# A change to a kernel

A Trainium2 kernel in Tile for eight cores. Each change is traced through the code before it is run; then its result is given, and at the end why.

## The inputs

From the reference program:

~~~python
kernel_name = 'mk_sandwich_d2_jaxref_r8_72d48a'
~~~

The reference program's inputs, by name, type and shape, before any split over the cores:

~~~text
L0_attn_x: bfloat16 [8, 512, 128]
L0_attn_ln1_w: bfloat16 [6, 128]
L0_attn_ln1_b: bfloat16 [6, 128]
L0_attn_wq: bfloat16 [6, 128, 128]
L0_attn_wk: bfloat16 [6, 128, 128]
L0_attn_wv: bfloat16 [6, 128, 128]
L0_attn_wo: bfloat16 [6, 128, 128]
L0_attn_bo: bfloat16 [6, 128]
L0_attn_ln2_w: bfloat16 [6, 128]
L0_attn_ln2_b: bfloat16 [6, 128]
L0_attn_w1: bfloat16 [6, 128, 512]
L0_attn_w2: bfloat16 [6, 512, 128]
L0_ffn_W_fc: bfloat16 [512, 128]
L0_ffn_W_proj: bfloat16 [128, 512]
L1_attn_Win: bfloat16 [128, 128]
L1_attn_bin_: bfloat16 [128]
L1_attn_A_log: bfloat16 [128, 64]
L1_attn_B: bfloat16 [128, 64]
L1_attn_C: bfloat16 [128, 64]
L1_attn_Dp: bfloat16 [128]
L1_attn_dt: bfloat16 [128]
L1_attn_Wout: bfloat16 [128, 128]
L1_attn_bout: bfloat16 [128]
L1_ffn_W_r: bfloat16 [128, 128]
L1_ffn_W_k: bfloat16 [128, 128]
L1_ffn_W_v: bfloat16 [128, 128]
L1_ffn_mu_r: bfloat16 [128]
L1_ffn_mu_k: bfloat16 [128]
~~~

## The kernel

This version passes the check below.

~~~python
import math
import numpy as np
import ml_dtypes
import concourse.bass as bass
import concourse.tile as tile
from concourse import mybir
F = mybir.ActivationFunctionType
A = mybir.AluOpType
AX = mybir.AxisListType
BF = mybir.dt.bfloat16
F32 = mybir.dt.float32
F32R = mybir.dt.float32r
DEPTH = 6
NLIM, QLIM = 1.0, 0.1
GROUP = [list(range(8))]
SH = ("core_a", "core_b", "hbm")
def input_shard_spec():
    return {
        "L0_attn_x": (SH, None, None),
        "L1_attn_A_log": (SH, None),
        "L1_attn_B": (SH, None),
        "L1_attn_C": (SH, None),
        "L1_attn_Dp": (SH,),
        "L1_attn_dt": (SH,),
    }
def _spike_thresholds():
    def count(y):
        m, c = 0.0, 0
        for _ in range(5):
            m = 0.9 * m + y - (1.0 if m > 1.0 else 0.0)
            c += m > 1.0
        return c
    th = []
    for k in range(1, 6):
        lo, hi = 0.0, 4.0
        for _ in range(80):
            mid = 0.5 * (lo + hi)
            lo, hi = (lo, mid) if count(mid) >= k else (mid, hi)
        th.append(hi)
    return th
def _consts():
    bf = ml_dtypes.bfloat16
    eye = np.eye(128, dtype=np.float32)
    cen = eye - 1.0 / 128
    blk = np.kron(np.eye(8), np.ones((16, 16))).astype(np.float32)
    small = np.concatenate([eye, cen, blk, 0.5 * cen, np.kron(np.eye(8), np.ones((16, 1)))], axis=1).astype(bf)
    p = np.arange(128)
    f = np.arange(512)
    l = 4 * p[:, None] + np.arange(4)[None, :]
    th = 2 * np.pi * (f + 0.25) / 512
    ang = l[:, :, None] * th[None, None, :]
    fwd = np.stack([np.cos(ang), np.sin(ang)], axis=1).reshape(128, 2 * 4 * 512).astype(bf)
    fp = (np.arange(4)[None, :] * 128 + p[:, None])
    lc = 4 * (np.arange(512) % 128) + np.arange(512) // 128
    ang2 = (2 * np.pi * (fp + 0.25) / 512)[:, :, None] * lc[None, None, :]
    inv = (np.stack([np.cos(ang2), np.sin(ang2)], axis=1) / 512).reshape(128, 2 * 4 * 512).astype(bf)
    return small, fwd, inv
def kernel(tc, ins, outs):
    nc = tc.nc
    small_np, fwd_np, inv_np = _consts()
    small_d = nc.inline_tensor(small_np, name="c_small")
    fwd_d = nc.inline_tensor(fwd_np, name="c_fwd")
    inv_d = nc.inline_tensor(inv_np, name="c_inv")
    TH = _spike_thresholds()
    H2 = range(2)
    with (
        tc.sbuf_pool(name="cst", bufs=1) as cst,
        tc.sbuf_pool(name="wrk", bufs=2) as wrk,
        tc.psum_pool(name="ps", bufs=1) as ps,
        nc.allow_low_precision(reason="bf16 branches"),
        nc.allow_non_contiguous_dma("weights"),
    ):
        V, S, G, T = nc.vector, nc.scalar, nc.gpsimd, nc.tensor
        def mm(out, lhsT, rhs, start=True, stop=True, **k):
            return T.matmul(out, lhsT, rhs, start=start, stop=stop, skip_group_check=True, **k)
        def bank(name, dt=F32, w=512):
            return ps.tile([128, w], dt, name=name, tag="w", bufs=5)
        def bgbank(name, dt=F32, w=512):
            return ps.tile([128, w], dt, name=name, tag="bg", bufs=1)
        def flat(ap):
            return ap.rearrange("p a b -> p (a b)")
        S.preload_act_table_set("natural_log_exp_and_others")
        def D(out, in_):
            nc.sync.dma_start(out=out, in_=in_)
        x0 = cst.tile([128, 4, 128], BF, name="x0")
        D(x0[:], ins["L0_attn_x"][0].rearrange("(p t) c -> p t c", t=4))
        small = cst.tile([128, 520], BF, name="small")
        D(small[:], small_d[:, :])
        I, C, BLK, CH, HB = small[:, 0:128], small[:, 128:256], small[:, 256:384], small[:, 384:512], small[:, 512:520]
        rowsA = cst.tile([12, 128], BF, name="rowsA")
        rowsB = cst.tile([22, 128], BF, name="rowsB")
        wqkv = cst.tile([128, 6, 3, 128], BF, name="wqkv")
        wo2 = cst.tile([128, 6, 5, 128], BF, name="wo2")
        w1 = cst.tile([128, 6, 512], BF, name="w1")
        L = lambda n: ins["L0_attn_" + n]
        D(rowsA[0:6, :], L("ln1_w")[:, :])
        for j, n in enumerate(("wq", "wk", "wv")):
            D(wqkv[:, 0, j, :], L(n)[0])
        D(rowsA[6:12, :], L("ln1_b")[:, :])
        D(rowsB[0:6, :], L("ln2_w")[:, :])
        D(rowsB[6:12, :], L("ln2_b")[:, :])
        D(rowsB[12:18, :], L("bo")[:, :])
        D(wo2[:, 0, 0, :], L("wo")[0])
        D(w1[:, 0, :], L("w1")[0])
        D(wo2[:, 0, 1:5, :], L("w2")[0].rearrange("(b f) c -> f b c", b=4))
        for k, n in enumerate(("L1_attn_bout", "L1_ffn_mu_r", "L1_ffn_mu_k", "L1_attn_bin_")):
            D(rowsB[18 + k:19 + k, :], ins[n][:].unsqueeze(0))
        for j, n in enumerate(("wq", "wk", "wv")):
            D(wqkv[:, 1:6, j, :], L(n)[1:6].rearrange("i p c -> p i c"))
        D(wo2[:, 1:6, 0, :], L("wo")[1:6].rearrange("i p c -> p i c"))
        D(w1[:, 1:6, :], L("w1")[1:6].rearrange("i p c -> p i c"))
        for i in range(1, DEPTH):
            D(wo2[:, i, 1:5, :], L("w2")[i].rearrange("(b f) c -> f b c", b=4))
        binr = cst.tile([1, 128], BF, name="binr")
        D(binr[:], ins["L1_attn_bin_"][:].unsqueeze(0))
        dpr = cst.tile([1, 16], BF, name="dpr")
        D(dpr[:], ins["L1_attn_Dp"][:].unsqueeze(0))
        ssm = cst.tile([8, 3, 2, 64], BF, name="ssm")
        for k, n in enumerate(("A_log", "B", "C")):
            D(ssm[:, k], ins["L1_attn_" + n].rearrange("(h d) n -> d h n", h=2))
        dtt = cst.tile([8, 2], BF, name="dtt")
        D(dtt[:], ins["L1_attn_dt"][:].rearrange("(h d) -> d h", h=2))
        fcw = cst.tile([128, 4, 128], BF, name="fcw")
        D(fcw[:], ins["L0_ffn_W_fc"].rearrange("(b f) c -> f b c", b=4))
        pjw = cst.tile([128, 512], BF, name="pjw")
        D(pjw[:], ins["L0_ffn_W_proj"][:, :])
        sq5 = cst.tile([128, 5, 128], BF, name="sq5")
        for k, n in enumerate(("L1_attn_Win", "L1_attn_Wout", "L1_ffn_W_r", "L1_ffn_W_k", "L1_ffn_W_v")):
            D(sq5[:, k], ins[n][:, :])
        fwd = cst.tile([128, 2, 4, 512], BF, name="fwd")
        D(fwd[:].rearrange("p a b c -> p (a b c)"), fwd_d[:, :])
        inv = cst.tile([128, 2, 4, 512], BF, name="inv")
        D(inv[:].rearrange("p a b c -> p (a b c)"), inv_d[:, :])
        def const(name, v, dt=F32, w=1):
            t = cst.tile([128, w], dt, name=name)
            V.memset(t[:], v)
            return t
        eps = const("eps", 1e-5)
        eps25 = const("eps25", 25e-5)
        eps4 = const("eps4", 4e-5)
        oc = const("oc", 1.0 / 128, BF)
        o1 = const("o1", 1.0, BF, 128)
        nth = cst.tile([128, 5], F32, name="nth")
        for k in range(5):
            V.memset(nth[:, k:k + 1], -float(TH[k]))
        bs = cst.tile([128, 4, 6], F32, name="bs")
        mv = cst.tile([128, 4, 2], F32, name="mv")
        lv0 = cst.tile([128, 4], F32, name="lv0")
        rs0 = cst.tile([128, 4], F32, name="rs0")
        h0 = cst.tile([128, 4, 128], F32R, name="h0")
        for h in H2:
            sl = slice(2 * h, 2 * h + 2)
            for t in (2 * h, 2 * h + 1):
                V.bn_stats(bs[:, t, :], x0[:, t, :])
            for t in (2 * h, 2 * h + 1):
                V.bn_aggr(mv[:, t, :], bs[:, t, :])
            S.activation(lv0[:, sl], mv[:, sl, 1], F.Ln, bias=eps[:, 0:1])
            S.activation(rs0[:, sl], lv0[:, sl], F.Exp, scale=-0.5)
        Ir = cst.tile([128, 128], F32R, name="Ir")
        V.tensor_copy(Ir[:], I)
        for t in range(4):
            V.tensor_scalar(h0[:, t, :], x0[:, t, :], mv[:, t, 0:1], rs0[:, t:t + 1], op0=A.subtract, op1=A.mult)
        Z = [ps.tile([128, 512], F32, name=f"Z{h}", tag="Z", bufs=2) for h in H2]
        def enter():
            for h in H2:
                for t in range(2):
                    mm(Z[h][:, t * 128:t * 128 + 128], h0[:, 2 * h + t, :], Ir[:], start=t == 0)
        enter()
        ZA = [z[:, 0:256] for z in Z]
        def columns(rows, n, name):
            p = bgbank(name + "_p", BF, 1024)
            T.transpose(p[:, 0:n], rows[:], I[0:n, 0:n])
            v = cst.tile([128, n], F32, name=name)
            V.tensor_copy(v[:], p[:, 0:n])
            b = cst.tile([128, n], BF, name=name + "b")
            V.tensor_copy(b[:], p[:, 0:n])
            return v, b
        vA, vAb = columns(rowsA, 12, "vA")
        def ln(h, src, cb=None, out=None, fine=False, e=eps):
            cp = wrk.tile([128, 256], F32 if fine else BF, name="cp", tag=f"cp{h}{fine}")
            sq = wrk.tile([128, 256], BF, name="sq", tag=f"sq{h}")
            def copy():
                if cb is None:
                    V.tensor_copy(cp[:], src)
                else:
                    V.tensor_scalar(cp[:], src, cb, None, op0=A.add)
            if True:
                S.activation(sq[:], src, F.Square, bias=0.0 if cb is None else cb)
                copy()
            else:
                copy()
                V.tensor_tensor(sq[:], cp[:], cp[:], op=A.mult)
            r = bank("lnr")
            for t in range(2):
                mm(r[:, 256 + t:257 + t], sq[:, t * 128:t * 128 + 128], oc[:])
            spare = bank("spare")
            for _ in range(6):
                mm(spare[:, 0:128], I, sq[:, 0:128])
            lv = wrk.tile([128, 2], F32, name="lv", tag=f"lv{h}")
            S.activation(lv[:], r[:, 256:258], F.Ln, bias=e[:, 0:1])
            rs = wrk.tile([128, 2], F32R if fine else BF, name="rs", tag=f"rs{h}{fine}")
            S.activation(rs[:], lv[:], F.Exp, scale=-0.5)
            for t in range(2):
                mm(r[:, t * 128:t * 128 + 128], rs[:, t:t + 1].to_broadcast([128, 128]), Ir[:] if fine else I)
            if out is None:
                out = wrk.tile([128, 256], F32R if fine else BF, name="xn", tag=f"xn{h}{fine}")[:]
            a, b = cp[:], r[:, 0:256]
            if len(out.shape) == 3:
                a, b = (v.rearrange("p (a b) -> p a b", a=2) for v in (a, b))
            V.tensor_tensor(out, a, b, op=A.mult)
            return out
        If = cst.tile([128, 128], F32, name="If")
        G.tensor_copy(If[:], I)
        bqs = cst.tile([128, 6, 4], F32, name="bqs")
        def prep_a(i):
            wf = cst.tile([128, 3, 128], BF, name=f"wf{i}")
            E = V if i == 0 else G
            E.tensor_scalar(flat(wf[:]), flat(wqkv[:, i]), vA[:, i:i + 1], 1.0, op0=A.mult, op1=A.mult)
            pb = bgbank("pq")
            mm(pb[:, 0:1], wqkv[:, i, 0, :], vAb[:, 6 + i:7 + i])
            mm(pb[:, 1:2], wqkv[:, i, 2, :], vAb[:, 6 + i:7 + i])
            sqw = wrk.tile([128, 256], BF, name="sqw")
            G.tensor_tensor(sqw[:], flat(wf[:])[:, 0:256], flat(wf[:])[:, 0:256], op=A.mult)
            bq = bqs[:, i, :]
            V.tensor_copy(bq[:, 0:2], pb[:, 0:2])
            return dict(wf=wf, bq=bq, sqw=sqw)
        def prep_b(i, d, cb):
            E = V if i == 0 else G
            l2w, l2b, bo = vBs[0][:, i:i + 1], vBs[1][:, 6 + i:7 + i], vBs[1][:, 12 + i:13 + i]
            woc = cst.tile([128, 5, 128], BF, name=f"woc{i}")
            smm = wrk.tile([128, 5], F32, name="smm")
            if i == 0:
                sm = wrk.tile([128, 5], F32, name="sm")
                V.tensor_reduce(sm[:], wo2[:, i], axis=AX.X, op=A.add)
                V.tensor_scalar(smm[:], sm[:], 1.0 / 128, None, op0=A.mult)
                V.tensor_tensor(woc[:], wo2[:, i], smm[:].unsqueeze(2).to_broadcast([128, 5, 128]), op=A.subtract)
            else:
                tr = wrk.tile([128, 5, 128], F32, name="tr")
                src, k, at = wo2[:, i], 64, 0
                while k >= 1:
                    dst = tr[:, :, at:at + k]
                    G.tensor_tensor(dst, src[:, :, 0:k], src[:, :, k:2 * k], op=A.add)
                    src, at, k = dst, at + k, k // 2
                G.tensor_scalar(smm[:].unsqueeze(2), src, 1.0 / 128, 1.0, op0=A.mult, op1=A.mult)
                G.tensor_tensor(woc[:], wo2[:, i], smm[:].unsqueeze(2).to_broadcast([128, 5, 128]), op=A.subtract)
            w1f = cst.tile([128, 512], BF, name=f"w1f{i}")
            E.tensor_scalar(w1f[:], w1[:, i], l2w, 0.99, op0=A.mult, op1=A.mult)
            pb = bgbank("pb")
            for k in range(2):
                mm(pb[:, 10 + k:11 + k], d["sqw"][:, k * 128:k * 128 + 128], o1[:, 0:1])
            V.tensor_copy(d["bq"][:, 2:4], pb[:, 10:12])
            for b in range(4):
                mm(pb[:, b:b + 1], w1[:, i, b * 128:b * 128 + 128], l2b)
            b1 = cst.tile([128, 4], F32, name=f"b1{i}")
            V.tensor_scalar(b1[:], pb[:, 0:4], 0.99, None, op0=A.mult)
            bb = wrk.tile([128, 5], BF, name="bb")
            V.tensor_copy(bb[:, 0:4], pb[:, 0:4])
            V.tensor_copy(bb[:, 4:5], d["bq"][:, 1:2])
            mm(pb[:, 8:9], woc[:, 0, :], bb[:, 4:5], stop=False)
            mm(pb[:, 8:9], C, bo, start=False)
            for b in range(4):
                mm(pb[:, 9:10], woc[:, 1 + b, :], bb[:, b:b + 1], start=b == 0, stop=b == 3)
            cbs = cst.tile([128, 2], F32, name=f"cbs{i}")
            if cb is None:
                V.tensor_copy(cbs[:, 0:1], pb[:, 8:9])
            else:
                V.tensor_tensor(cbs[:, 0:1], pb[:, 8:9], cb, op=A.add)
            V.scalar_tensor_tensor(cbs[:, 1:2], pb[:, 9:10], 0.01, cbs[:, 0:1], op0=A.mult, op1=A.add)
            pt = bgbank("pt", BF, 1024)
            for b in range(4):
                T.transpose(pt[:, b * 128:b * 128 + 128], w1[:, i, b * 128:b * 128 + 128], I)
            w1t = wrk.tile([128, 512], BF, name="w1t")
            S.activation(w1t[:], pt[:, 0:512], F.Copy)
            pl = bgbank("pl")
            for b in range(4):
                mm(pl[:, 0:128], w1t[:, b * 128:b * 128 + 128], woc[:, 1 + b, :], start=b == 0, stop=b == 3)
            lin = cst.tile([128, 128], BF, name=f"lin{i}")
            V.tensor_scalar(lin[:], pl[:, 0:128], l2w, 0.01, op0=A.mult, op1=A.mult)
            d.update(w1f=w1f, woc=woc, b1=b1, lin=lin, ca=cbs[:, 0:1], cf=cbs[:, 1:2])
        P = [prep_a(0)]
        vs = [cst.tile([128, 2, 128], BF, name=f"vs{h}") for h in H2]
        vBs = []
        def layer(i, safe=False, between=None):
            d = P[i]
            wf = d["wf"]
            cb = P[i - 1]["cf"] if i else None
            kq, vp, ek, eq = [], [], [], []
            xs = [ln(h, ZA[h], cb) for h in H2]
            if safe:
                km = wrk.tile([128, 3], F32, name="km")
                for h in H2:
                    kT = bank("kT")
                    mm(kT[:, 0:256], wf[:, 1, :], xs[h])
                    V.tensor_reduce(km[:, h:h + 1], kT[:, 0:256], axis=AX.X, op=A.max, negate=True)
                V.tensor_tensor(km[:, 2:3], km[:, 0:1], km[:, 1:2], op=A.min)
                dk = wrk.tile([128, 128], BF, name="dk")
                V.tensor_scalar(dk[:], I, km[:, 2:3], None, op0=A.mult)
                dq = wrk.tile([128, 128], BF, name="dq")
                V.tensor_scalar(dq[:], I, d["bq"][:, 0:1], None, op0=A.mult)
            for h in H2:
                x = xs[h]
                q, v = bank("kq"), bank("vp")
                kq.append(q), vp.append(v)
                e1 = wrk.tile([128, 256], BF, name="eq", tag=f"eq{h}")
                e2 = wrk.tile([128, 256], BF, name="ek", tag=f"ek{h}")
                eq.append(e1), ek.append(e2)
                def qside():
                    mm(q[:, 256:512], wf[:, 0, :], x, start=h == 0)
                    if safe:
                        qt = bank("qt")
                        for t in range(2):
                            mm(qt[:, t * 128:t * 128 + 128], x[:, t * 128:t * 128 + 128], wf[:, 0, :], start=t == 0)
                            mm(qt[:, t * 128:t * 128 + 128], o1[:], dq[:], start=False)
                        nm = wrk.tile([128, 16], F32, name="nm")
                        V.tensor_reduce(nm[:], qt[:, 0:256].rearrange("p (a b) -> p a b", b=16), axis=AX.X, op=A.max, negate=True)
                        nme = wrk.tile([128, 16, 16], BF, name="nme")
                        V.tensor_copy(nme[:], nm[:].unsqueeze(2).to_broadcast([128, 16, 16]))
                        for t in range(2):
                            mm(q[:, 256 + t * 128:384 + t * 128], flat(nme[:, 8 * t:8 * t + 8, :]), I, start=False)
                    return lambda: S.activation(e1[:], q[:, 256:512], F.Exp, bias=d["bq"][:, 0:1])
                def kside():
                    for t in range(2):
                        mm(q[:, t * 128:t * 128 + 128], x[:, t * 128:t * 128 + 128], wf[:, 1, :], start=h == 1 and t == 0)
                        if safe:
                            mm(q[:, t * 128:t * 128 + 128], o1[:], dk[:], start=False)
                    return lambda: S.activation(e2[:], q[:, 0:256], F.Exp)
                order = (qside, kside) if h == 0 else (kside, qside)
                acts = [f() for f in order]
                for a in acts:
                    a()
                for t in range(2):
                    mm(v[:, t * 128:t * 128 + 128], x[:, t * 128:t * 128 + 128], wf[:, 2, :], start=t == 0)
                V.tensor_copy(flat(vs[h][:]), v[:, 0:256])
            if between is not None:
                between()
            cx = bank("cx")
            for h in H2:
                for t in range(2):
                    mm(cx[:, 0:128], vs[h][:, t, :], ek[h][:, t * 128:t * 128 + 128], start=h == 0 and t == 0)
            for h in H2:
                for t in range(2):
                    mm(cx[:, 128:129], ek[h][:, t * 128:t * 128 + 128], o1[:, 0:1], start=False)
            cm = wrk.tile([128, 128], BF, name="cm")
            V.tensor_tensor(cm[:], cx[:, 0:128], BLK, op=A.mult)
            rk = wrk.tile([128, 1], F32, name="rk")
            V.reciprocal(rk[:], cx[:, 128:129])
            mm(cx[:, 256:384], cm[:], d["woc"][:, 0, :], start=False)
            M = wrk.tile([128, 128], BF, name="M")
            V.tensor_scalar(M[:], cx[:, 256:384], rk[:, 0:1], 1.0, op0=A.mult, op1=A.mult)
            for h in H2:
                for t in range(2):
                    mm(vp[h][:, 256 + 8 * t:264 + 8 * t], eq[h][:, t * 128:t * 128 + 128], HB, start=t == 0)
                r_ = wrk.tile([128, 16], F32, name="rq", tag=f"rq{h}")
                V.reciprocal(r_[:], vp[h][:, 256:272])
                x_ = wrk.tile([128, 16, 16], BF, name="rse", tag=f"rse{h}")
                V.tensor_copy(x_[:], r_[:].unsqueeze(2).to_broadcast([128, 16, 16]))
                for t in range(2):
                    mm(vp[h][:, t * 128:t * 128 + 128], flat(x_[:, 8 * t:8 * t + 8, :]), I, start=False)
                n_ = wrk.tile([128, 256], BF, name="qn", tag=f"qn{h}")
                V.tensor_tensor(n_[:], eq[h][:], vp[h][:, 0:256], op=A.mult)
                mm(ZA[h], M[:], n_[:], start=False)
            xs = [ln(h, ZA[h], d["ca"]) for h in H2]
            for h in H2:
                x = xs[h]
                hss = []
                for b in range(4):
                    hp = bank("hp")
                    mm(hp[:, 0:256], d["w1f"][:, b * 128:b * 128 + 128], x)
                    hs = wrk.tile([128, 256], BF, name="hs", tag=f"hs{h}", bufs=4)
                    if b == 1 or (b == 3 and h == 0):
                        V.tensor_scalar(hs[:], hp[:, 0:256], d["b1"][:, b:b + 1], 0.0, op0=A.add, op1=A.max)
                    else:
                        S.activation(hs[:], hp[:, 0:256], F.Relu, bias=d["b1"][:, b:b + 1])
                    hss.append(hs)
                mm(ZA[h], d["lin"][:], x, start=False)
                for b in range(4):
                    mm(ZA[h], d["woc"][:, 1 + b, :], hss[b][:], start=False)
        def first():
            vBs.extend(columns(rowsB, 22, "vB"))
            prep_b(0, P[0], None)
        for i in range(DEPTH):
            layer(i, between=first if i == 0 else None)
            if i + 1 < DEPTH:
                P.append(prep_a(i + 1))
                prep_b(i + 1, P[i + 1], P[i]["cf"])
        g4 = cst.tile([128, 4], F32, name="g4")
        gb = cst.tile([128, 6], F32, name="gb")
        G.tensor_tensor(gb[:], bqs[:, :, 0], bqs[:, :, 0], op=A.mult)
        V.tensor_reduce(g4[:, 0:1], gb[:], axis=AX.X, op=A.max)
        V.tensor_reduce(g4[:, 1:2], bqs[:, :, 2:4], axis=AX.XY, op=A.max)
        V.tensor_scalar(g4[:, 2:3], g4[:, 0:1], 1.0 / QLIM**2, None, op0=A.mult)
        V.scalar_tensor_tensor(g4[:, 3:4], g4[:, 1:2], 128.0 / NLIM**2, g4[:, 2:3], op0=A.mult, op1=A.max)
        gp = bgbank("gp")
        T.transpose(gp[0:1, 0:128], g4[:, 3:4], If[:])
        g1 = cst.tile([1, 2], F32, name="g1")
        V.tensor_reduce(g1[:, 0:1], gp[0:1, 0:128], axis=AX.X, op=A.max)
        gi = cst.tile([1, 1], mybir.dt.int32, name="gi")
        V.tensor_scalar(gi[:], g1[:, 0:1], 1.0, None, op0=A.is_gt)
        def transposed(src, n, name, dt=BF):
            p = bgbank(name + "_p", BF, 1024)
            for k in range(n):
                T.transpose(p[:, k * 128:k * 128 + 128], src(k), I)
            o = cst.tile([128, n * 128], dt, name=name)
            S.activation(o[:], p[:, 0:n * 128], F.Copy)
            return o
        fcT = transposed(lambda k: fcw[:, k, :], 4, "fcT", F32R)
        pjT = transposed(lambda k: pjw[:, k * 128:k * 128 + 128], 4, "pjT", F32R)
        s4 = transposed(lambda k: sq5[:, (0, 2, 3, 4)[k], :], 4, "s4")
        winT, wrT, wkT, wvT = (s4[:, k * 128:k * 128 + 128] for k in range(4))
        po = bgbank("po")
        mm(po[:, 0:128], sq5[:, 1, :], C)
        mm(po[:, 128:129], C, vBs[1][:, 18:19], start=False)
        mm(po[:, 256:384], o1[0:1, :], binr[:], start=False)
        woutT = cst.tile([128, 128], BF, name="woutT")
        V.tensor_copy(woutT[:], po[:, 0:128])
        boutc = cst.tile([128, 1], F32, name="boutc")
        V.tensor_copy(boutc[:], po[:, 128:129])
        binb = cst.tile([128, 128], BF, name="binb")
        V.tensor_copy(binb[:], po[:, 256:384])
        mixes = []
        for k, wt in ((19, wrT), (20, wkT)):
            a = cst.tile([128, 128], BF, name=f"mixa{k}")
            V.tensor_scalar(a[:], wt, vBs[0][:, k:k + 1], None, op0=A.mult)
            om = cst.tile([128, 1], F32, name=f"om{k}")
            V.tensor_scalar(om[:], vBs[0][:, k:k + 1], -1.0, 1.0, op0=A.mult, op1=A.add)
            b = cst.tile([128, 128], BF, name=f"mixb{k}")
            V.tensor_scalar(b[:], wt, om[:, 0:1], None, op0=A.mult)
            mixes.append((a, b))
        a1 = cst.tile([8, 2, 64], F32, name="a1")
        S.activation(a1[:], ssm[:, 0], F.Exp, scale=-1.0)
        dtb = dtt[:].unsqueeze(2).to_broadcast([8, 2, 64])
        ld = cst.tile([8, 2, 2, 64], F32, name="ld")
        V.tensor_tensor(ld[:, 0], a1[:], dtb, op=A.mult)
        cb = cst.tile([8, 2, 64], F32, name="cb")
        V.tensor_tensor(cb[:], ssm[:, 1], ssm[:, 2], op=A.mult)
        V.tensor_tensor(ld[:, 1], cb[:], dtb, op=A.mult)
        lt_p = bgbank("lt_p")
        for k in range(2):
            T.transpose(lt_p[:, 8 * k:8 * k + 8], ld[:, k].rearrange("d h n -> d (h n)"), If[0:8, 0:8])
        lt = cst.tile([128, 16], F32, name="lt")
        V.tensor_copy(lt[:], lt_p[:, 0:16])
        io = cst.tile([128, 128], F32, name="io")
        G.iota(io[:], [[4, 128]], base=0, channel_multiplier=0, allow_small_or_imprecise_dtypes=True)
        pw = cst.tile([128, 8, 128], F32, name="pw")
        G.tensor_tensor(pw[:], lt[:, 0:8].unsqueeze(2).to_broadcast([128, 8, 128]), io[:].unsqueeze(1).to_broadcast([128, 8, 128]), op=A.mult)
        pwe = cst.tile([128, 8, 128], F32R, name="pwe")
        for k in range(4):
            S.activation(pwe[:, 2 * k:2 * k + 2], pw[:, 2 * k:2 * k + 2], F.Exp, scale=-1.0)
        wq4 = cst.tile([128, 8, 2, 4], F32R, name="wq4")
        V.tensor_scalar(wq4[:].rearrange("p a b c -> p (a b c)"), io[:, 0:64], 0.0, None, op0=A.mult)
        eq4 = cst.tile([128, 4, 8], F32, name="eq4")
        for q in range(4):
            S.activation(eq4[:, q, :], lt[:, 0:8], F.Exp, scale=-float(q))
        for hh in range(2):
            sl = slice(64 * hh, 64 * hh + 64)
            for q in range(4):
                V.tensor_tensor(wq4[sl, :, hh, q], eq4[sl, q, :], lt[sl, 8:16], op=A.mult)
        kk_p = bgbank("kk_p")
        for dd in range(8):
            mm(kk_p[:, dd * 8:dd * 8 + 8], pwe[:, dd, :], wq4[:, dd].rearrange("p a b -> p (a b)"))
        kk = cst.tile([128, 4, 16], BF, name="kk")
        V.tensor_copy(kk[:].rearrange("p q (h d) -> p d h q", h=2), kk_p[:, 0:64].rearrange("p (d h q) -> p d h q", h=2, q=4))
        kf_p = bgbank("kf_p")
        for cs in range(2):
            for fb in range(4):
                sl = slice((cs * 4 + fb) * 16, (cs * 4 + fb) * 16 + 16)
                for q in range(4):
                    mm(kf_p[:, sl], fwd[:, cs, q, fb * 128:fb * 128 + 128], kk[:, q, :], start=q == 0, stop=q == 3 and cs == 1)
                if cs == 0:
                    mm(kf_p[:, sl], o1[0:1, :], dpr[:], start=False)
        kmine = cst.tile([128, 128], BF, name="kmine")
        V.tensor_copy(kmine[:], kf_p[:, 0:128])
        kall = cst.tile([128, 8, 128], BF, name="kall")
        with tc.collective(replica_groups=GROUP, shared_outs=[kall[:]], sems=1) as cc:
            (rk_,) = cc.sems
            n_ = cc.remote_dma_broadcast_einops(kall[:], kmine[:], remote_sem=rk_, repeat="R p f -> S p R f")
            cc.wait_inc(rk_, n_, acquire=[kall[:]])
        kv = kall[:].rearrange("p r (s d) -> p s r d", s=8)
        KRR = cst.tile([128, 4, 2, 128], BF, name="KRR")
        KII = cst.tile([128, 4, 2, 128], BF, name="KII")
        for cs in H2:
            G.tensor_copy(KRR[:, :, cs, :].rearrange("p s (r d) -> p s r d", r=8), kv[:, 0:4])
            G.tensor_copy(KII[:, :, cs, :].rearrange("p s (r d) -> p s r d", r=8), kv[:, 4:8])
        xt_p = bgbank("xt_p", BF, 1024)
        for t in range(4):
            T.transpose(xt_p[:, t * 128:t * 128 + 128], x0[:, t, :], I)
        x0T = cst.tile([128, 512], BF, name="x0T")
        V.tensor_copy(x0T[:], xt_p[:, 0:512])
        unsafe = nc.values_load(gi[0:1, 0:1], min_val=0, max_val=1)
        with tc.If(unsafe > 0):
            enter()
            for i in range(DEPTH):
                layer(i, safe=True)
        def keep(k, h, dt=F32R):
            return cst.tile([128, 256], dt, name=f"t{k}_{h}")[:]
        t1, t2, t3, XA = [], [], [], []
        for h in H2:
            t1.append(ln(h, ZA[h], P[5]["cf"], keep(1, h), fine=True))
            x = ps.tile([128, 512], F32, name=f"X{h}", tag="Z", bufs=2)
            mm(x[:, 0:256], C, x0T[:, h * 256:h * 256 + 256], stop=False)
            mm(x[:, 0:256], Ir[:], t1[h], start=False)
            XA.append(x[:, 0:256])
        h2s = [[], []]
        zs = [ln(h, XA[h], fine=True) for h in H2]
        for h in H2:
            z = zs[h]
            for b in range(4):
                hp = bank("hp2")
                mm(hp[:, 0:256], fcT[:, b * 128:b * 128 + 128], z)
                h2 = wrk.tile([128, 256], F32R, name="h2", tag=f"h2{h}", bufs=4)
                hr = wrk.tile([128, 256], F32, name="hr", tag=f"hr{h}")
                S.activation(hr[:], hp[:, 0:256], F.Relu)
                (G if b == 1 else V).tensor_tensor(h2[:], hr[:], hr[:], op=A.mult)
                h2s[h].append(h2)
        yp = [bank("yp") for h in H2]
        cn = [bank("cnt") for h in H2]
        for h in H2:
            for b in range(4):
                mm(yp[h][:, 0:256], pjT[:, b * 128:b * 128 + 128], h2s[h][b][:], start=b == 0, stop=b == 3)
        for k in range(5):
            for h in H2:
                sk = wrk.tile([128, 256], BF, name="sk", tag=f"sk{h}", bufs=3)
                if h == 0:
                    V.tensor_scalar(sk[:], yp[h][:, 0:256], float(TH[k]), None, op0=A.is_gt)
                else:
                    S.activation(sk[:], yp[h][:, 0:256], F.Sign, bias=nth[:, k:k + 1])
                mm(cn[h][:, 0:256], (C, CH)[h], sk[:], start=k == 0, stop=k == 4)
        for h in H2:
            t2.append(ln(h, cn[h][:, 0:256], None, keep(2, h), e=eps25))
            mm(XA[h], Ir[:], t2[h], start=False)
        u = wrk.tile([128, 4, 128], BF, name="u")
        zs = [ln(h, XA[h]) for h in H2]
        for h in H2:
            z = zs[h]
            up = bank("up")
            for t in range(2):
                mm(up[:, t * 128:t * 128 + 128], z[:, t * 128:t * 128 + 128], winT, start=t == 0)
            V.tensor_tensor(u[:, 2 * h:2 * h + 2], up[:, 0:256].rearrange("p (a b) -> p a b", a=2), binb[:].unsqueeze(1).to_broadcast([128, 2, 128]), op=A.add)
        ufs = [bank("uf") for g in H2]
        for g in H2:
            for fb in range(2):
                for cs in range(2):
                    at = (2 * fb + cs) * 128
                    for t in range(4):
                        f0 = (2 * g + fb) * 128
                        mm(ufs[g][:, at:at + 128], fwd[:, cs, t, f0:f0 + 128], u[:, t, :], start=t == 0 and fb == 0 and cs == 0)
        yts = [bank("yt") for h in H2]
        for g in H2:
            p = ufs[g]
            us = wrk.tile([128, 2, 2, 128], BF, name="us")
            S.activation(us[:].rearrange("p a b c -> p (a b c)"), p[:], F.Copy)
            pa = wrk.tile([128, 2, 2, 128], BF, name="pa")
            pb = wrk.tile([128, 2, 2, 128], BF, name="pb")
            V.tensor_tensor(pa[:], us[:], KRR[:, 2 * g:2 * g + 2], op=A.mult)
            V.tensor_tensor(pb[:], us[:], KII[:, 2 * g:2 * g + 2], op=A.mult)
            yr = wrk.tile([128, 2, 128], BF, name="yr")
            yi = wrk.tile([128, 2, 128], BF, name="yi")
            V.tensor_tensor(yr[:], pa[:, :, 0], pb[:, :, 1], op=A.subtract)
            V.tensor_tensor(yi[:], pa[:, :, 1], pb[:, :, 0], op=A.add)
            for cs, y in ((0, yr), (1, yi)):
                for h in H2:
                    for fb in range(2):
                        mm(yts[h][:, 0:256], y[:, fb, :], inv[:, cs, 2 * g + fb, h * 256:h * 256 + 256], start=g == 0 and cs == 0 and fb == 0)
        for h in H2:
            ys = wrk.tile([128, 256], BF, name="ys", tag=f"ys{h}")
            S.activation(ys[:], yts[h][:, 0:256], F.Copy)
            op_ = bank("op")
            mm(op_[:, 0:256], woutT[:], ys[:])
            t3.append(ln(h, op_[:, 0:256], boutc[:, 0:1], keep(3, h)))
            mm(XA[h], Ir[:], t3[h], start=False)
        z3 = wrk.tile([128, 4, 130], BF, name="z3")
        V.memset(z3[:, 3, 0:2], 0.0)
        for h in H2:
            ln(h, XA[h], None, z3[:, 2 * h:2 * h + 2, 2:130])
        cur = lambda s: z3[:, s, 2:130]
        prv = lambda s: z3[:, s - 1, 2:130] if s else z3[:, 3, 1:129]
        (ra, rb), (ka, kb) = mixes
        mine = [cst.tile([128, 256], BF, name=f"mine{h}") for h in H2]
        bsb, rps, ovs, st = [None, None], [None, None], [None, None], [None, None]
        for h in (1, 0):
            fo = bgbank("fo")
            for t in range(2):
                dst = fo[:, t * 128:t * 128 + 128]
                mm(dst, I, x0[:, 2 * h + t, :], start=t == 0)
                for tk in (t1, t2, t3):
                    mm(dst, tk[h][:, t * 128:t * 128 + 128], Ir[:], start=False)
            b_ = wrk.tile([128, 256], F32, name="bsb", tag=f"bsb{h}")
            S.activation(b_[:], fo[:, 0:256], F.Copy)
            bsb[h] = b_
        for h in (1, 0):
            rp, kp = bank("rp"), bank("kp")
            rps[h] = rp
            for t in range(2):
                s_ = 2 * h + t
                dst = kp[:, t * 128:t * 128 + 128]
                mm(dst, ka[:], cur(s_), start=t == 0)
                mm(dst, kb[:], prv(s_), start=False)
            for t in range(2):
                s_ = 2 * h + t
                dst = rp[:, t * 128:t * 128 + 128]
                mm(dst, cur(s_), ra[:], start=t == 0)
                mm(dst, prv(s_), rb[:], start=False)
            k2 = wrk.tile([128, 256], BF, name="k2", tag=f"k2{h}")
            kr = wrk.tile([128, 256], BF, name="kr", tag=f"kr{h}")
            S.activation(kr[:], kp[:, 0:256], F.Relu)
            V.tensor_tensor(k2[:], kr[:], kr[:], op=A.mult)
            rg = wrk.tile([128, 256], F32, name="rg", tag=f"rg{h}")
            S.activation(rg[:], rp[:, 0:256], F.Tanh, scale=0.5)
            vv = bank("vv")
            for t in range(2):
                mm(vv[:, t * 128:t * 128 + 128], k2[:, t * 128:t * 128 + 128], wvT, start=t == 0)
            ov = wrk.tile([128, 2, 128], F32, name="ov", tag=f"ov{h}")
            V.scalar_tensor_tensor(flat(ov[:]), rg[:], 1.0, vv[:, 0:256], op0=A.add, op1=A.mult)
            ovs[h] = ov
        S.preload_act_table_set("natural_log_exp_and_others")
        for h in (1, 0):
            ov = ovs[h]
            b6 = wrk.tile([128, 2, 6], F32, name="b6", tag=f"b6{h}")
            m2 = wrk.tile([128, 2, 2], F32, name="m2", tag=f"m2{h}")
            for t in range(2):
                V.bn_stats(b6[:, t, :], ov[:, t, :])
            for t in range(2):
                V.bn_aggr(m2[:, t, :], b6[:, t, :])
            l_ = wrk.tile([128, 2], F32, name="l4", tag=f"l4{h}")
            S.activation(l_[:], m2[:, :, 1], F.Ln, bias=eps4[:, 0:1])
            r_ = wrk.tile([128, 2], F32, name="r4", tag=f"r4{h}")
            S.activation(r_[:], l_[:], F.Exp, scale=-0.5)
            t4 = cst.tile([128, 2, 128], F32, name=f"t4_{h}")
            for t in range(2):
                V.tensor_scalar(t4[:, t, :], ov[:, t, :], m2[:, t, 0:1], r_[:, t:t + 1], op0=A.subtract, op1=A.mult)
            V.tensor_tensor(mine[h][:], flat(t4[:]), bsb[h][:], op=A.add)
        every = [cst.tile([128, 8, 256], BF, name=f"every{h}") for h in H2]
        with tc.collective(replica_groups=GROUP, shared_outs=[every[1][:], every[0][:]], sems=2) as cc:
            n_ = [cc.remote_dma_broadcast_einops(every[h][:], mine[h][:], remote_sem=cc.sems[h], repeat="R p f -> S p R f") for h in (1, 0)]
            for h in (1, 0):
                cc.wait_inc(cc.sems[h], n_[1 - h], acquire=[every[h][:]])
        for h in (1, 0):
            nc.sync.dma_start(out=outs[0].rearrange("b (p t) c -> p b t c", t=4)[:, :, 2 * h:2 * h + 2, :], in_=every[h][:].rearrange("p r (t c) -> p r t c", t=2))
~~~

## The check

Each version is built for the chip and then run in the instruction-level simulator with its race detector on. The run must end, and the outputs must be finite and agree with the reference within bounds. A version can fail by a data race, a semaphore race, a deadlock, NaN or inf, wrong values, a read of memory that it has not written, or a refusal by the build. The simulator fills memory that was never written with NaN and refuses most reads of bytes that still belong to an earlier tile. Tile gives a tile its slot at its first write; tiles of one tag take their slots in the order in which the code first writes them, while other ready work may be reordered; a deadlock over slots is found when the kernel is built.

## Change 1, to the kernel above

~~~diff
--- before.py
+++ after.py
@@ -486,149 +486,154 @@
             T.transpose(xt_p[:, t * 128:t * 128 + 128], x0[:, t, :], I)
         x0T = cst.tile([128, 512], BF, name="x0T")
         V.tensor_copy(x0T[:], xt_p[:, 0:512])
+        kept = {(k, h): cst.tile([128, 256], F32R, name=f"t{k}_{h}") for k in (1, 2, 3) for h in H2}
+        mine = [cst.tile([128, 256], BF, name=f"mine{h}") for h in H2]
+        def keep(k, h):
+            return kept[k, h][:]
+        def rest():
+            t1, t2, t3, XA = [], [], [], []
+            for h in H2:
+                t1.append(ln(h, ZA[h], P[5]["cf"], keep(1, h), fine=True))
+                x = Z[h][:, 256:512]
+                mm(x, C, x0T[:, h * 256:h * 256 + 256], stop=False)
+                mm(x, Ir[:], t1[h], start=False)
+                XA.append(x)
+            h2s = [[], []]
+            zs = [ln(h, XA[h], fine=True) for h in H2]
+            for h in H2:
+                z = zs[h]
+                for b in range(4):
+                    hp = bank("hp2")
+                    mm(hp[:, 0:256], fcT[:, b * 128:b * 128 + 128], z)
+                    h2 = wrk.tile([128, 256], F32R, name="h2", tag=f"h2{h}", bufs=4)
+                    hr = wrk.tile([128, 256], F32, name="hr", tag=f"hr{h}")
+                    S.activation(hr[:], hp[:, 0:256], F.Relu)
+                    (G if b == 1 else V).tensor_tensor(h2[:], hr[:], hr[:], op=A.mult)
+                    h2s[h].append(h2)
+            yp = [bank("yp") for h in H2]
+            cn = [bank("cnt") for h in H2]
+            for h in H2:
+                for b in range(4):
+                    mm(yp[h][:, 0:256], pjT[:, b * 128:b * 128 + 128], h2s[h][b][:], start=b == 0, stop=b == 3)
+            for k in range(5):
+                for h in H2:
+                    sk = wrk.tile([128, 256], BF, name="sk", tag=f"sk{h}", bufs=3)
+                    if h == 0:
+                        V.tensor_scalar(sk[:], yp[h][:, 0:256], float(TH[k]), None, op0=A.is_gt)
+                    else:
+                        S.activation(sk[:], yp[h][:, 0:256], F.Sign, bias=nth[:, k:k + 1])
+                    mm(cn[h][:, 0:256], (C, CH)[h], sk[:], start=k == 0, stop=k == 4)
+            for h in H2:
+                t2.append(ln(h, cn[h][:, 0:256], None, keep(2, h), e=eps25))
+                mm(XA[h], Ir[:], t2[h], start=False)
+            u = wrk.tile([128, 4, 128], BF, name="u")
+            zs = [ln(h, XA[h]) for h in H2]
+            for h in H2:
+                z = zs[h]
+                up = bank("up")
+                for t in range(2):
+                    mm(up[:, t * 128:t * 128 + 128], z[:, t * 128:t * 128 + 128], winT, start=t == 0)
+                V.tensor_tensor(u[:, 2 * h:2 * h + 2], up[:, 0:256].rearrange("p (a b) -> p a b", a=2), binb[:].unsqueeze(1).to_broadcast([128, 2, 128]), op=A.add)
+            ufs = [bank("uf") for g in H2]
+            for g in H2:
+                for fb in range(2):
+                    for cs in range(2):
+                        at = (2 * fb + cs) * 128
+                        for t in range(4):
+                            f0 = (2 * g + fb) * 128
+                            mm(ufs[g][:, at:at + 128], fwd[:, cs, t, f0:f0 + 128], u[:, t, :], start=t == 0 and fb == 0 and cs == 0)
+            yts = [bank("yt") for h in H2]
+            for g in H2:
+                p = ufs[g]
+                us = wrk.tile([128, 2, 2, 128], BF, name="us")
+                S.activation(us[:].rearrange("p a b c -> p (a b c)"), p[:], F.Copy)
+                pa = wrk.tile([128, 2, 2, 128], BF, name="pa")
+                pb = wrk.tile([128, 2, 2, 128], BF, name="pb")
+                V.tensor_tensor(pa[:], us[:], KRR[:, 2 * g:2 * g + 2], op=A.mult)
+                V.tensor_tensor(pb[:], us[:], KII[:, 2 * g:2 * g + 2], op=A.mult)
+                yr = wrk.tile([128, 2, 128], BF, name="yr")
+                yi = wrk.tile([128, 2, 128], BF, name="yi")
+                V.tensor_tensor(yr[:], pa[:, :, 0], pb[:, :, 1], op=A.subtract)
+                V.tensor_tensor(yi[:], pa[:, :, 1], pb[:, :, 0], op=A.add)
+                for cs, y in ((0, yr), (1, yi)):
+                    for h in H2:
+                        for fb in range(2):
+                            mm(yts[h][:, 0:256], y[:, fb, :], inv[:, cs, 2 * g + fb, h * 256:h * 256 + 256], start=g == 0 and cs == 0 and fb == 0)
+            for h in H2:
+                ys = wrk.tile([128, 256], BF, name="ys", tag=f"ys{h}")
+                S.activation(ys[:], yts[h][:, 0:256], F.Copy)
+                op_ = bank("op")
+                mm(op_[:, 0:256], woutT[:], ys[:])
+                t3.append(ln(h, op_[:, 0:256], boutc[:, 0:1], keep(3, h)))
+                mm(XA[h], Ir[:], t3[h], start=False)
+            z3 = wrk.tile([128, 4, 130], BF, name="z3")
+            V.memset(z3[:, 3, 0:2], 0.0)
+            for h in H2:
+                ln(h, XA[h], None, z3[:, 2 * h:2 * h + 2, 2:130])
+            cur = lambda s: z3[:, s, 2:130]
+            prv = lambda s: z3[:, s - 1, 2:130] if s else z3[:, 3, 1:129]
+            (ra, rb), (ka, kb) = mixes
+            bsb, rps, ovs, st = [None, None], [None, None], [None, None], [None, None]
+            for h in (1, 0):
+                fo = bgbank("fo")
+                for t in range(2):
+                    dst = fo[:, t * 128:t * 128 + 128]
+                    mm(dst, I, x0[:, 2 * h + t, :], start=t == 0)
+                    for tk in (t1, t2, t3):
+                        mm(dst, tk[h][:, t * 128:t * 128 + 128], Ir[:], start=False)
+                b_ = wrk.tile([128, 256], F32, name="bsb", tag=f"bsb{h}")
+                S.activation(b_[:], fo[:, 0:256], F.Copy)
+                bsb[h] = b_
+            for h in (1, 0):
+                rp, kp = bank("rp"), bank("kp")
+                rps[h] = rp
+                for t in range(2):
+                    s_ = 2 * h + t
+                    dst = kp[:, t * 128:t * 128 + 128]
+                    mm(dst, ka[:], cur(s_), start=t == 0)
+                    mm(dst, kb[:], prv(s_), start=False)
+                for t in range(2):
+                    s_ = 2 * h + t
+                    dst = rp[:, t * 128:t * 128 + 128]
+                    mm(dst, cur(s_), ra[:], start=t == 0)
+                    mm(dst, prv(s_), rb[:], start=False)
+                k2 = wrk.tile([128, 256], BF, name="k2", tag=f"k2{h}")
+                kr = wrk.tile([128, 256], BF, name="kr", tag=f"kr{h}")
+                S.activation(kr[:], kp[:, 0:256], F.Relu)
+                V.tensor_tensor(k2[:], kr[:], kr[:], op=A.mult)
+                rg = wrk.tile([128, 256], F32, name="rg", tag=f"rg{h}")
+                S.activation(rg[:], rp[:, 0:256], F.Tanh, scale=0.5)
+                vv = bank("vv")
+                for t in range(2):
+                    mm(vv[:, t * 128:t * 128 + 128], k2[:, t * 128:t * 128 + 128], wvT, start=t == 0)
+                ov = wrk.tile([128, 2, 128], F32, name="ov", tag=f"ov{h}")
+                V.scalar_tensor_tensor(flat(ov[:]), rg[:], 1.0, vv[:, 0:256], op0=A.add, op1=A.mult)
+                ovs[h] = ov
+            S.preload_act_table_set("natural_log_exp_and_others")
+            for h in (1, 0):
+                ov = ovs[h]
+                b6 = wrk.tile([128, 2, 6], F32, name="b6", tag=f"b6{h}")
+                m2 = wrk.tile([128, 2, 2], F32, name="m2", tag=f"m2{h}")
+                for t in range(2):
+                    V.bn_stats(b6[:, t, :], ov[:, t, :])
+                for t in range(2):
+                    V.bn_aggr(m2[:, t, :], b6[:, t, :])
+                l_ = wrk.tile([128, 2], F32, name="l4", tag=f"l4{h}")
+                S.activation(l_[:], m2[:, :, 1], F.Ln, bias=eps4[:, 0:1])
+                r_ = wrk.tile([128, 2], F32, name="r4", tag=f"r4{h}")
+                S.activation(r_[:], l_[:], F.Exp, scale=-0.5)
+                t4 = wrk.tile([128, 2, 128], F32, name="t4", tag=f"t4{h}")
+                for t in range(2):
+                    V.tensor_scalar(t4[:, t, :], ov[:, t, :], m2[:, t, 0:1], r_[:, t:t + 1], op0=A.subtract, op1=A.mult)
+                V.tensor_tensor(mine[h][:], flat(t4[:]), bsb[h][:], op=A.add)
         unsafe = nc.values_load(gi[0:1, 0:1], min_val=0, max_val=1)
-        with tc.If(unsafe > 0):
+        with tc.If(unsafe < 1) as cmp:
+            rest()
+        with cmp.Else():
             enter()
             for i in range(DEPTH):
                 layer(i, safe=True)
-        def keep(k, h, dt=F32R):
-            return cst.tile([128, 256], dt, name=f"t{k}_{h}")[:]
-        t1, t2, t3, XA = [], [], [], []
-        for h in H2:
-            t1.append(ln(h, ZA[h], P[5]["cf"], keep(1, h), fine=True))
-            x = ps.tile([128, 512], F32, name=f"X{h}", tag="Z", bufs=2)
-            mm(x[:, 0:256], C, x0T[:, h * 256:h * 256 + 256], stop=False)
-            mm(x[:, 0:256], Ir[:], t1[h], start=False)
-            XA.append(x[:, 0:256])
-        h2s = [[], []]
-        zs = [ln(h, XA[h], fine=True) for h in H2]
-        for h in H2:
-            z = zs[h]
-            for b in range(4):
-                hp = bank("hp2")
-                mm(hp[:, 0:256], fcT[:, b * 128:b * 128 + 128], z)
-                h2 = wrk.tile([128, 256], F32R, name="h2", tag=f"h2{h}", bufs=4)
-                hr = wrk.tile([128, 256], F32, name="hr", tag=f"hr{h}")
-                S.activation(hr[:], hp[:, 0:256], F.Relu)
-                (G if b == 1 else V).tensor_tensor(h2[:], hr[:], hr[:], op=A.mult)
-                h2s[h].append(h2)
-        yp = [bank("yp") for h in H2]
-        cn = [bank("cnt") for h in H2]
-        for h in H2:
-            for b in range(4):
-                mm(yp[h][:, 0:256], pjT[:, b * 128:b * 128 + 128], h2s[h][b][:], start=b == 0, stop=b == 3)
-        for k in range(5):
-            for h in H2:
-                sk = wrk.tile([128, 256], BF, name="sk", tag=f"sk{h}", bufs=3)
-                if h == 0:
-                    V.tensor_scalar(sk[:], yp[h][:, 0:256], float(TH[k]), None, op0=A.is_gt)
-                else:
-                    S.activation(sk[:], yp[h][:, 0:256], F.Sign, bias=nth[:, k:k + 1])
-                mm(cn[h][:, 0:256], (C, CH)[h], sk[:], start=k == 0, stop=k == 4)
-        for h in H2:
-            t2.append(ln(h, cn[h][:, 0:256], None, keep(2, h), e=eps25))
-            mm(XA[h], Ir[:], t2[h], start=False)
-        u = wrk.tile([128, 4, 128], BF, name="u")
-        zs = [ln(h, XA[h]) for h in H2]
-        for h in H2:
-            z = zs[h]
-            up = bank("up")
-            for t in range(2):
-                mm(up[:, t * 128:t * 128 + 128], z[:, t * 128:t * 128 + 128], winT, start=t == 0)
-            V.tensor_tensor(u[:, 2 * h:2 * h + 2], up[:, 0:256].rearrange("p (a b) -> p a b", a=2), binb[:].unsqueeze(1).to_broadcast([128, 2, 128]), op=A.add)
-        ufs = [bank("uf") for g in H2]
-        for g in H2:
-            for fb in range(2):
-                for cs in range(2):
-                    at = (2 * fb + cs) * 128
-                    for t in range(4):
-                        f0 = (2 * g + fb) * 128
-                        mm(ufs[g][:, at:at + 128], fwd[:, cs, t, f0:f0 + 128], u[:, t, :], start=t == 0 and fb == 0 and cs == 0)
-        yts = [bank("yt") for h in H2]
-        for g in H2:
-            p = ufs[g]
-            us = wrk.tile([128, 2, 2, 128], BF, name="us")
-            S.activation(us[:].rearrange("p a b c -> p (a b c)"), p[:], F.Copy)
-            pa = wrk.tile([128, 2, 2, 128], BF, name="pa")
-            pb = wrk.tile([128, 2, 2, 128], BF, name="pb")
-            V.tensor_tensor(pa[:], us[:], KRR[:, 2 * g:2 * g + 2], op=A.mult)
-            V.tensor_tensor(pb[:], us[:], KII[:, 2 * g:2 * g + 2], op=A.mult)
-            yr = wrk.tile([128, 2, 128], BF, name="yr")
-            yi = wrk.tile([128, 2, 128], BF, name="yi")
-            V.tensor_tensor(yr[:], pa[:, :, 0], pb[:, :, 1], op=A.subtract)
-            V.tensor_tensor(yi[:], pa[:, :, 1], pb[:, :, 0], op=A.add)
-            for cs, y in ((0, yr), (1, yi)):
-                for h in H2:
-                    for fb in range(2):
-                        mm(yts[h][:, 0:256], y[:, fb, :], inv[:, cs, 2 * g + fb, h * 256:h * 256 + 256], start=g == 0 and cs == 0 and fb == 0)
-        for h in H2:
-            ys = wrk.tile([128, 256], BF, name="ys", tag=f"ys{h}")
-            S.activation(ys[:], yts[h][:, 0:256], F.Copy)
-            op_ = bank("op")
-            mm(op_[:, 0:256], woutT[:], ys[:])
-            t3.append(ln(h, op_[:, 0:256], boutc[:, 0:1], keep(3, h)))
-            mm(XA[h], Ir[:], t3[h], start=False)
-        z3 = wrk.tile([128, 4, 130], BF, name="z3")
-        V.memset(z3[:, 3, 0:2], 0.0)
-        for h in H2:
-            ln(h, XA[h], None, z3[:, 2 * h:2 * h + 2, 2:130])
-        cur = lambda s: z3[:, s, 2:130]
-        prv = lambda s: z3[:, s - 1, 2:130] if s else z3[:, 3, 1:129]
-        (ra, rb), (ka, kb) = mixes
-        mine = [cst.tile([128, 256], BF, name=f"mine{h}") for h in H2]
-        bsb, rps, ovs, st = [None, None], [None, None], [None, None], [None, None]
-        for h in (1, 0):
-            fo = bgbank("fo")
-            for t in range(2):
-                dst = fo[:, t * 128:t * 128 + 128]
-                mm(dst, I, x0[:, 2 * h + t, :], start=t == 0)
-                for tk in (t1, t2, t3):
-                    mm(dst, tk[h][:, t * 128:t * 128 + 128], Ir[:], start=False)
-            b_ = wrk.tile([128, 256], F32, name="bsb", tag=f"bsb{h}")
-            S.activation(b_[:], fo[:, 0:256], F.Copy)
-            bsb[h] = b_
-        for h in (1, 0):
-            rp, kp = bank("rp"), bank("kp")
-            rps[h] = rp
-            for t in range(2):
-                s_ = 2 * h + t
-                dst = kp[:, t * 128:t * 128 + 128]
-                mm(dst, ka[:], cur(s_), start=t == 0)
-                mm(dst, kb[:], prv(s_), start=False)
-            for t in range(2):
-                s_ = 2 * h + t
-                dst = rp[:, t * 128:t * 128 + 128]
-                mm(dst, cur(s_), ra[:], start=t == 0)
-                mm(dst, prv(s_), rb[:], start=False)
-            k2 = wrk.tile([128, 256], BF, name="k2", tag=f"k2{h}")
-            kr = wrk.tile([128, 256], BF, name="kr", tag=f"kr{h}")
-            S.activation(kr[:], kp[:, 0:256], F.Relu)
-            V.tensor_tensor(k2[:], kr[:], kr[:], op=A.mult)
-            rg = wrk.tile([128, 256], F32, name="rg", tag=f"rg{h}")
-            S.activation(rg[:], rp[:, 0:256], F.Tanh, scale=0.5)
-            vv = bank("vv")
-            for t in range(2):
-                mm(vv[:, t * 128:t * 128 + 128], k2[:, t * 128:t * 128 + 128], wvT, start=t == 0)
-            ov = wrk.tile([128, 2, 128], F32, name="ov", tag=f"ov{h}")
-            V.scalar_tensor_tensor(flat(ov[:]), rg[:], 1.0, vv[:, 0:256], op0=A.add, op1=A.mult)
-            ovs[h] = ov
-        S.preload_act_table_set("natural_log_exp_and_others")
-        for h in (1, 0):
-            ov = ovs[h]
-            b6 = wrk.tile([128, 2, 6], F32, name="b6", tag=f"b6{h}")
-            m2 = wrk.tile([128, 2, 2], F32, name="m2", tag=f"m2{h}")
-            for t in range(2):
-                V.bn_stats(b6[:, t, :], ov[:, t, :])
-            for t in range(2):
-                V.bn_aggr(m2[:, t, :], b6[:, t, :])
-            l_ = wrk.tile([128, 2], F32, name="l4", tag=f"l4{h}")
-            S.activation(l_[:], m2[:, :, 1], F.Ln, bias=eps4[:, 0:1])
-            r_ = wrk.tile([128, 2], F32, name="r4", tag=f"r4{h}")
-            S.activation(r_[:], l_[:], F.Exp, scale=-0.5)
-            t4 = cst.tile([128, 2, 128], F32, name=f"t4_{h}")
-            for t in range(2):
-                V.tensor_scalar(t4[:, t, :], ov[:, t, :], m2[:, t, 0:1], r_[:, t:t + 1], op0=A.subtract, op1=A.mult)
-            V.tensor_tensor(mine[h][:], flat(t4[:]), bsb[h][:], op=A.add)
+            rest()
         every = [cst.tile([128, 8, 256], BF, name=f"every{h}") for h in H2]
         with tc.collective(replica_groups=GROUP, shared_outs=[every[1][:], every[0][:]], sems=2) as cc:
             n_ = [cc.remote_dma_broadcast_einops(every[h][:], mine[h][:], remote_sem=cc.sems[h], repeat="R p f -> S p R f") for h in (1, 0)]
~~~

### Trace

1. Hunks, in the diff's order.
 - `kept` and `mine` are now named before the branch: six `[128, 256]` F32R tiles and two BF tiles in `cst`. `keep(k, h)` returns an existing tile.
 - The tail of the kernel becomes `rest()`. It touches tags `w`, `bg` and `wrk`, `z3`, `mine`, and the Z banks.
 - X changes from a new tile of tag `Z` to `Z[h][:, 256:512]`.
 - `t4` moves from `cst` to `wrk` with tag `t4{h}`.
 - The branch becomes `If(unsafe < 1)` with `rest()`, then `Else` with `enter()`, six safe layers and `rest()`.

2. Does X in the upper half of a Z bank damage ZA? A Z tile is `[128, 512]` F32, which is 2048 bytes, one bank. ZA is columns 0 to 255 and X is columns 256 to 511. `mm(x, C, x0T[...], stop=False)` has start=True by default. The Trainium skill's PSUM page states that such a matmul clears the written bits of the whole 2 KiB bank in the quadrants written, but leaves data alone. ZA's values therefore survive with clear bits. A later start=False matmul onto ZA would overwrite, so the later writers of ZA matter. Inside `rest()` none exists: each remaining accumulation in the Z banks names `x` or `XA[h]`. ZA's only reader there is `ln(h, ZA[h], P[5]["cf"], keep(1, h), fine=True)`, issued before the clear.

3. X's own sum, h=0. The first matmul overwrites 256 columns and sets their bits on all four quadrants. `mm(x, Ir[:], t1[h], start=False)` then adds, as do those for t2 and t3. Is there another start=True matmul in that bank between them? `hp2`, `yp`, `cnt`, `up`, `uf`, `yt`, `op` and `lnr` are all tag `w`, and `fo` is tag `bg`. Neither shares a bank with Z. The sum is C·x0T + t1 + t2 + t3 as before.

4. Collision in the shared bank. `ln` for h=0 reads ZA[0] by `S.activation(sq[:], src, F.Square, ...)` and by `V.tensor_scalar(cp[:], src, cb, ...)`, after which PE writes columns 256 to 511 of the same bank. The columns differ, but the PSUM page says accesses of two engines to one bank and quadrant collide whatever the columns. Tile orders any same-bank pair of two engines within one tensor, and here both halves are the one tensor `Z[h]`. So the matmul waits for both reads. Keeping X as a slice of Z, rather than as a separate alias, is what brings it under that rule.

5. Else path over the same bank. At runtime only one branch runs, so on entry to Else Z holds layer 5's result. `enter()` runs t=0 with start=True: bits cleared, columns 0 to 127 written. Then t=1 with start=False finds clear bits on columns 128 to 255 and overwrites. The layers add with start=False onto set bits. `mm(ZA[h], ...)` ends before `rest()` starts. The X matmul again starts fresh, so columns 256 to 511 need no earlier value.

6. Is the condition inverted correctly? `gi` is 1 when `g1 > 1`, with bounds 0 and 1. `unsafe < 1` holds for 0, the safe case, and runs `rest()` alone. For 1, Else recomputes and then runs `rest()`. Both give what the old sequence gave. `cmp.Else()` directly follows its If.

7. Who writes `mine` and `kept` before a read? `t1.append(...)` fills `kept[1, h]`, similarly 2 and 3, and each is read in the `fo` loop of the same call. `V.tensor_tensor(mine[h][:], ...)` is in `rest()`, which runs in either branch. The broadcast after the branch therefore reads written bytes whichever side ran. These tiles get their slot at the first write, inside If; each has its own name in a bufs=1 pool, so nothing takes the slot between If and Else. The printed lines do not show how Tile merges the waits of the two branches for the broadcast; Tile generates the semaphores for its conditional blocks.

8. Slots and PSUM space. Tags: `w` 5, `bg` 1, `Z` 2, together 8 banks. Tag Z now has only its two original tiles, so there is no longer a release of Z0 for X0. In `rest()`, tag `w` peaks at yp0, yp1, cnt0, cnt1: four. The `ln` on cnt then wants `lnr` and `spare`. All five sign steps precede it, so yp0 and yp1 are free by then, and `lnr` needs one of three slots. For uf0, uf1, yt0, yt1, at most three are live, since yt0 and yt1 are first written only after the copy of uf0. `op`, `lnr` and `spare` of one h come with at most one yt live: four at most. The `kp`, `rp`, `vv` group is three per h, and its next allocations wait only on finished readers. A second trace of `rest()` in Else repeats this order after the branch's own tiles are released. No cycle is found.

9. `t4{h}`: 1 KiB per slot, two slots, two tags, 4 KiB in place of 2 KiB in `cst`. The growth is small. Each call writes one `t4` per h and reads it for `mine[h]`; the second trace takes another slot or waits for the first one's reader.

10. Python scopes. `rest` assigns `h`, `t`, `k`, `x`, `p`, `u` and `t1` locally, each before use. `C`, `CH`, `I`, `Ir`, `P`, `Z`, `mixes`, `KRR`, `KII`, `x0T` and `binb` are never assigned in it and are bound outside before the call. `st` stays unused.

11. Activation tables. `rest()` uses Ln, Exp, Square, Relu, Copy, Sign and Tanh, ending with `S.preload_act_table_set("natural_log_exp_and_others")` before the last Ln and Exp. Could Else start with the Tanh set that the If trace loaded? At runtime it starts with the set active before the branch, and the compiled end state of If is the preloaded natural-log set. Layers use Ln and Exp, both in that set; loads are placed per block in any case.

12. Engines in the branch. `rest()` adds `G.tensor_tensor(h2, hr, hr)` on SBUF tiles, legal for GpSimd, with no PSUM operand. `values_load` names no engine subset, and no DMA or collective moved into the branch; the broadcast stays after it.

13. Weighing. The riskiest new access is the start=True X matmul into ZA's bank. It closes because `t1.append(ln(h, ZA[h], ...))` precedes it, same-tensor bank ordering holds it back, and no later line accumulates onto ZA without `enter()` first. The remaining doubt is the handling of tiles first written inside If and read after both branches; the printed lines show no fault there. The forecast is a pass.

Verdict before the run: it passes the check (chance of passing: 77 in 100).

### Result

The version passed the check.

## Why change 1 passed

A near version deadlocked:

~~~text
concourse.bass_interp.DeadlockException: Deadlock detected!
Tile X0_1923 (needed by I-1924, InstMatmult from kernel.py::75) is waiting for a slot of tag 'Z' of pool 'ps' (bufs=2); all of that tag's slots are held by Z0_201, Z1_202.
Tile fo_2360 (needed by I-2361, InstMatmult from kernel.py::75) is waiting for a slot of tag 'bg' of pool 'ps' (bufs=1); all of that tag's slots are held by fo_2349.
If the tiles on a line above must be live at the same time, raise bufs= for their tag or give some of them another tag.
Core 0, ins I-1925, InstMatmult from kernel.py::75 deadlocked waiting for instruction I-1924, InstMatmult from kernel.py::75 to start in instruction I-1925
[cut]
~~~

From that version to this one:

~~~diff
--- before.py
+++ after.py
@@ -495,8 +495,8 @@
             for h in H2:
                 t1.append(ln(h, ZA[h], P[5]["cf"], keep(1, h), fine=True))
-                x = ps.tile([128, 512], F32, name=f"X{h}", tag="Z", bufs=2)
-                mm(x[:, 0:256], C, x0T[:, h * 256:h * 256 + 256], stop=False)
-                mm(x[:, 0:256], Ir[:], t1[h], start=False)
-                XA.append(x[:, 0:256])
+                x = Z[h][:, 256:512]
+                mm(x, C, x0T[:, h * 256:h * 256 + 256], stop=False)
+                mm(x, Ir[:], t1[h], start=False)
+                XA.append(x)
             h2s = [[], []]
             zs = [ln(h, XA[h], fine=True) for h in H2]
~~~

The place most likely to break was where X gets its PSUM. In the near version, `ps.tile([128, 512], F32, name=f"X{h}", tag="Z", bufs=2)` asked for a third and fourth tile of tag `Z`, which has two slots. Inside the If arm Z0 and Z1 are not released: they are also used outside that arm, before the If and again in the Else arm, by `enter()` and the layers. Its message names the wait and the holders: X0_1923 waits for tag 'Z', "all of that tag's slots are held by Z0_201, Z1_202". The wait of fo_2360 on fo_2349 is likely a consequence, since `fo` adds t2 and t3, which derive from X.

`x = Z[h][:, 256:512]` asks for no slot. The sharing is sound. The start=True matmul `mm(x, C, ...)` clears written bits over the whole bank but no data (PSUM page). ZA is read by `ln` beforehand and is next accumulated only after `enter()`, whose t == 0 matmul starts again. Same-bank accesses of two engines within one tensor are ordered by Tile.

In the kernel before the change, the If stood ahead of X, so Z had no later user once `ln` had read it. The wait and its holders come from the message; that the uses outside the If arm keep Z0 and Z1 from release there is read from the code; the rule on bits comes from the skill page.

On a chip. No chip run of this version is shown, and a pass in the simulator leaves that open.

The trace in hindsight. The forecast was right. Step 8 meets the line that decides the slots: "there is no longer a release of Z0 for X0", with 5 + 1 + 2 = 8 banks recounted. It does not say why that release would be impossible here, namely the uses of Z outside the If arm, before the If and again in the Else arm. Steps 2, 4 and 5 close the other risk, the clearing of bits in a shared bank, soundly. Step 7 left open how waits of the two arms merge for the broadcast; the pass settles this for the simulated run. Whichever arm the test inputs did not take is not run.

To carry over. When code moves into an If arm and that arm or the Else arm still uses older tiles, check that no new tile in the first arm needs a slot of a tag those older tiles fill. If a bank is shared instead, check that after a start=True matmul in one half no start=False matmul is meant to add to the sum already in the other half: it would overwrite; the data stays readable.
